# A change to a kernel

A Trainium2 kernel in Tile. Each change is traced through the code before it is run; then its result is given, and at the end why.

## The inputs

From the reference program:

~~~python
kernel_name = 'mk_prb_d1_jaxref_r4_e641d0'
_drawn_inputs = setup_inputs
def setup_inputs(seed: int=0):
    np.random.seed(seed)
    _w = jnp.asarray
    def _L0_attn_setup():
        import jax, jax.numpy as jnp
        import numpy as np
        B, S, H, NH = (1, 1024, 256, 16)
        DH = H // NH
        def _split_heads(x):
            b, s, h = x.shape
            return jnp.transpose(x.reshape(b, s, NH, DH), (0, 2, 1, 3))
        key = jax.random.key(seed)
        ks = jax.random.split(key, 9)
        sc = 0.02
        return {'queries': jax.random.normal(ks[0], (B, S, H), jnp.float32), 'keys': jax.random.normal(ks[1], (B, S, H), jnp.float32), 'values': jax.random.normal(ks[2], (B, S, H), jnp.float32), 'Wq_w': jax.random.normal(ks[3], (H, H), jnp.float32) * sc, 'Wq_b': jax.random.normal(ks[4], (H,), jnp.float32) * sc, 'Wk_w': jax.random.normal(ks[5], (H, H), jnp.float32) * sc, 'Wk_b': jax.random.normal(ks[6], (H,), jnp.float32) * sc, 'Wv_w': jax.random.normal(ks[7], (H, H), jnp.float32) * sc, 'Wv_b': jax.random.normal(ks[8], (H,), jnp.float32) * sc}
    _L0_attn_in = _L0_attn_setup()
    def _L0_ffn_setup():
        import jax, jax.numpy as jnp
        import numpy as np
        MAX_VAL = 100.0
        key = jax.random.key(seed)
        k1, k2, k3 = jax.random.split(key, 3)
        B, S, D_IN, D_OUT = (4, 2048, 256, 256)
        x = jax.random.normal(k1, (B, S, D_IN), dtype=jnp.float32)
        weights = jax.random.normal(k2, (D_OUT, D_IN), dtype=jnp.float32)
        scale = jnp.ones((D_OUT,), dtype=jnp.float32)
        bias = jax.random.normal(k3, (D_OUT,), dtype=jnp.float32)
        return {'x': x, 'weights': weights, 'scale': scale, 'bias': bias}
    _L0_ffn_in = _L0_ffn_setup()
    _d = {'L0_attn_queries': _L0_attn_in['queries'], 'L0_attn_keys': _L0_attn_in['keys'], 'L0_attn_values': _L0_attn_in['values'], 'L0_attn_Wq_w': _L0_attn_in['Wq_w'], 'L0_attn_Wq_b': _L0_attn_in['Wq_b'], 'L0_attn_Wk_w': _L0_attn_in['Wk_w'], 'L0_attn_Wk_b': _L0_attn_in['Wk_b'], 'L0_attn_Wv_w': _L0_attn_in['Wv_w'], 'L0_attn_Wv_b': _L0_attn_in['Wv_b'], 'L0_ffn_weights': _L0_ffn_in['weights'], 'L0_ffn_scale': _L0_ffn_in['scale'], 'L0_ffn_bias': _L0_ffn_in['bias']}
    _x0 = _d['L0_attn_queries']
    _d['L0_attn_queries'] = jax.random.normal(jax.random.fold_in(jax.random.key(seed), 1), (16, 1024, 256), dtype=_x0.dtype)
    del _x0
    return _d
def setup_inputs(seed=0):
    import zlib
    import numpy as np
    out = dict(_drawn_inputs(seed))
    spreads = {'L0_ffn_scale': (1.0, 0.2)}
    factors = {'L0_attn_keys': 8.0,
     'L0_attn_values': 8.0,
     'L0_attn_Wq_w': 8.0,
     'L0_attn_Wq_b': 8.0,
     'L0_attn_Wk_w': 8.0,
     'L0_attn_Wk_b': 55.889,
     'L0_attn_Wv_w': 8.0,
     'L0_attn_Wv_b': 64.0}
    for name, (base, spread) in spreads.items():
        noise = np.random.default_rng([zlib.crc32(name.encode()), seed]).standard_normal(out[name].shape)
        drawn = base * np.exp(spread * noise) if base else spread * noise
        out[name] = jnp.asarray(drawn.astype(out[name].dtype))
    for name, factor in factors.items():
        out[name] = (out[name] * factor).astype(out[name].dtype)
    return out
~~~

## The kernel

This version passes the check below. Lines that stand in the diff are not repeated here, as marked.

~~~python
from contextlib import ExitStack
import concourse.bass as bass
import concourse.tile as tile
from concourse import mybir
from concourse.masks import make_identity
from concourse._compat import with_exitstack
F32 = mybir.dt.float32
F32R = mybir.dt.float32r
AF = mybir.ActivationFunctionType
ALU = mybir.AluOpType
AX = mybir.AxisListType
# ... lines 12 to 19 stand in the diff
        self._tc, self._engine = tc, engine
    def __getattr__(self, name):
        method = getattr(self._engine, name)
        def call(*args, **kwargs):
            return self._tc.keep_in_program_order(method(*args, **kwargs))
        return call
@with_exitstack
def kernel_body(
    ctx: ExitStack,
    tc: tile.TileContext,
    x_in: bass.AP,
    keysT: bass.AP,
    valuesT: bass.AP,
    wqT: bass.AP,
    bq: bass.AP,
    wkT: bass.AP,
    bk: bass.AP,
    wvT: bass.AP,
    bv: bass.AP,
    wfT: bass.AP,
    fscale: bass.AP,
    fbias: bass.AP,
    out: bass.AP,
    NB: int,
):
    nc = tc.nc
    S = 1024
    H = 256
    NH = 16
    DH = 16
    HALF = 512
    NTT = S // P
    NG = NH // 4
    NHG = NB * NG * 2
    NSTEP = NHG * NTT
    RMAX = 3 * DH
    RALL = RMAX + 2
    cp = ctx.enter_context(tc.tile_pool(name="cp", bufs=1))
    ld = ctx.enter_context(tc.tile_pool(name="ld", bufs=2))
    wk = ctx.enter_context(tc.tile_pool(name="wk", bufs=2))
    pr_ = ctx.enter_context(tc.tile_pool(name="probs", bufs=10))
    dr = ctx.enter_context(tc.tile_pool(name="dr", bufs=2, space=DRAM))
    ps = ctx.enter_context(tc.tile_pool(name="ps", bufs=3, space=PSUM))
    psm = ctx.enter_context(tc.tile_pool(name="psm", bufs=2, space=PSUM))
    psa = ctx.enter_context(tc.tile_pool(name="psa", bufs=1, space=PSUM))
    pe = InOrder(tc, nc.tensor)
    ve = InOrder(tc, nc.vector)
    ac = InOrder(tc, nc.scalar)
    sy = InOrder(tc, nc.sync)
# ... lines 69 to 79 stand in the diff
        queue.dma_start(
# ... lines 81 to 207 stand in the diff
            jj = hb * 2 + j2
            n = 0
# ... lines 210 to 221 stand in the diff
            acc,
            fsc.unsqueeze(1).to_broadcast([P, 2, H]),
            ALU.mult,
        )
    def residual(b, e, xn, y):
        xt = x_tiles[b, e]
        po.tensor_tensor(y, y, fbi.unsqueeze(1).to_broadcast([P, 4, H]), ALU.add)
        po.tensor_scalar(y, y, -100.0, 100.0, ALU.max, ALU.min)
# ... lines 230 to 256 stand in the diff
    def run_due(step):
        for k in sorted(agenda):
            if k <= step:
                for fn, args in agenda.pop(k):
# ... lines 261 to 279 stand in the diff
            bx["y"] = wk.tile([P, 4, H], F32, name="y", bufs=1)
# ... lines 281 to 318 stand in the diff
        b, g = divmod(bg, NG)
        pr, jj = divmod(t, 4)
        if t == 0 and part == 0:
            mts[hg] = wk.tile([P, 2, 2, 4, 2], F32, name="mt")
        t_q = QB[b, g]
        mp = psm.tile([P, 2, HALF], F32, name="mp")
        for par in range(2):
# ... lines 326 to 337 stand in the diff
        m1 = wk.tile([P, 16], F32, name="m1")
        ve.tensor_reduce(m1, mt.rearrange("p a c j t -> p (a c j) t"), AX.X, ALU.max)
        return m1
    def c_path(hg, m1):
        bg, e = divmod(hg, 2)
        b, g = divmod(bg, NG)
        tp = ps.tile([16, P], F32, name="ps")
        pe.transpose(tp, m1, ident)
        ch = wk.tile([16, 2, P], F32R, name="ch")
        ac.mul(ch[:, 0], tp, -1.0)
# ... lines 348 to 363 stand in the diff
        bg, e = divmod(hg, 2)
        b, g = divmod(bg, NG)
        pr, par = divmod(j, 2)
# ... lines 367 to 374 stand in the diff
        pt = pr_.tile([P, HALF], F32, name="pt")
        ac.activation(pt, sp, AF.Exp, scale=0.25)
        probs[n, j] = pt
# ... lines 378 to 384 stand in the diff
                    probs.pop((n, j)),
                    start=(t == 0),
                    stop=(t == NTT - 1),
                    tile_position=(0, j * 32),
                )
    avs = {}
    numer = {}
    rzb = {}
    def av_evac(hg):
        bg, e = divmod(hg, 2)
        if e == 0:
            avs[bg] = wk.tile([P, S], F32, name="avs")
        ac.copy(
            avs[bg][:, e * HALF : (e + 1) * HALF].rearrange("q (p jj) -> q jj p", jj=4),
            avp.rearrange("q (jj p) -> q jj p", jj=4),
        )
    def norm_gather(bg):
        b, g = divmod(bg, NG)
        m, gp = divmod(g, 2)
        a = avs.pop(bg)
        if gp == 0:
            numer[b, m] = wk.tile([P, S], F32, name="numer", bufs=1)
            rzb[b, m] = wk.tile([P, S], F32, name="rzb", bufs=1)
        nt = numer[b, m]
        z = wk.tile([P, 32], F32, name="z")
        for j in range(4):
            sy.dma_start(
                z[j * 32 : (j + 1) * 32],
# ... lines 413 to 421 stand in the diff
        ve.reciprocal(rz, zs.pop(bg))
        rd = dr.tile([4, S], F32, name="rd")
        sy.dma_start(rd.rearrange("j (q s) -> (j q) s", s=32), rz)
        rds[bg] = rd
    def norm_bcast(bg):
        b, g = divmod(bg, NG)
# ... lines 428 to 544 stand in the diff
            return
        m_unit(k, part)
        if part == 1:
            if k % NTT == NTT - 1:
# ... lines 549 to 555 stand in the diff
    def a_next(n):
        if not 0 <= n < NSTEP:
            return
        av_unit(n)
# ... lines 560 to 581 stand in the diff
                c_next()
            elif c == "D":
                run_due(dd.pop(0))
    run_due(NSTEP + 100)
    assert not agenda
_INS = [
    "L0_attn_queries",
    "L0_attn_keys",
    "L0_attn_values",
    "L0_attn_Wq_w",
    "L0_attn_Wq_b",
    "L0_attn_Wk_w",
    "L0_attn_Wk_b",
    "L0_attn_Wv_w",
    "L0_attn_Wv_b",
    "L0_ffn_weights",
    "L0_ffn_scale",
    "L0_ffn_bias",
]
_TRANSPOSED = {
    "L0_attn_keys",
    "L0_attn_values",
    "L0_attn_Wq_w",
    "L0_attn_Wk_w",
# ... lines 606 to 611 stand in the diff
        args.append(
            nc.dram_tensor(name, a.shape, mybir.dt.from_np(a.dtype), kind="ExternalInput").ap()
        )
    args.append(
        nc.dram_tensor("out_0_dram", (nb, 1024, 256), F32, kind="ExternalOutput").ap()
    )
    with tile.TileContext(nc) as tc:
        kernel_body(tc, *args, nb)
def kernel(**inputs):
    import numpy as np
    import concourse.bacc as bacc
    from concourse.bass_utils import run_bass_kernel_spmd
    nc = bacc.Bacc("TRN2", target_bir_lowering=False, num_devices=1)
    arrays = {}
    for name in _INS:
# ... lines 627 to 632 stand in the diff
    return r.results[0]["out_0_dram"]
~~~

## The check

Each version is built for the chip and then run in the instruction-level simulator with its race detector on. The run must end, and the outputs must be finite and agree with the reference within bounds. A version can fail by a data race, a semaphore race, a deadlock, NaN or inf, wrong values, a read of memory that it has not written, or a refusal by the build. The simulator fills memory that was never written with NaN and refuses most reads of bytes that still belong to an earlier tile. Tile gives a tile its slot at its first write; tiles of one tag take their slots in the order in which the code first writes them, while other ready work may be reordered; a deadlock over slots is found when the kernel is built.

## Change 1, to the kernel above

~~~diff
--- before.py
+++ after.py
@@ -12,8 +12,10 @@
 PSUM = bass.MemoryType.PSUM
 DRAM = bass.MemoryType.DRAM
 P = 128
-LEAD = 12
-PATTERN = "DSASMSMSDCSASMSMS"
+LEAD = 10
+EXTRA = 4
+PATTERN = "DSMSMSSADCSMSMSSA"
+RAMP = "DSMSMSSADCSMSMSSMA"
 AV_LAG = 1
 class InOrder:
     def __init__(self, tc, engine):
@@ -69,11 +71,20 @@
     po = InOrder(tc, nc.gpsimd)
     ident = cp.tile([P, P], F32, name="ident")
     make_identity(nc, ident)
+    pick_z = cp.tile([P, 4 * DH], F32, name="pick_z")
+    pick_n = cp.tile([P, 4 * DH], F32, name="pick_n")
+    def make_picks():
+        cols = ident.rearrange("k (j r) -> k j r", r=32)
+        for t, src in (
+            (pick_z, cols[:, :, DH : DH + 1].to_broadcast([P, 4, DH])),
+            (pick_n, cols[:, :, 0:DH]),
+        ):
+            po.tensor_copy(t.rearrange("k (j d) -> k j d", d=DH), src)
     nhalf = cp.tile([P, 4], F32, name="nhalf")
     po.memset(nhalf, -0.5)
     def column(src, name):
         t = cp.tile([P, 2], F32, name=name)
-        ac.dma_start(t, src.rearrange("(m p) -> p m", p=P))
+        sy.dma_start(t, src.rearrange("(m p) -> p m", p=P))
         return t
     def load_x(b, e, queue):
         t = ld.tile([P, 4, H], F32, name="xres", bufs=4)
@@ -81,127 +92,176 @@
             t, x_in[b, e * HALF : (e + 1) * HALF, :].rearrange("(p jj) c -> p jj c", jj=4)
         )
         return t
-    def fetch_w(src, queue, name, bufs):
-        raw = wk.tile([P, 2, H], F32, name=name, bufs=bufs)
-        queue.dma_start(raw, src.rearrange("(k p) o -> p k o", p=P))
-        return raw
-    def split_w(raw, parts):
-        ve.tensor_copy(parts[0], raw)
-        ve.tensor_tensor(parts[1], raw, parts[0].bitcast(F32), ALU.subtract)
-        return parts
-    def fetch_T(src, e, queue, raw):
+    def fetch_w(src, raw):
+        sy.dma_start(raw, src.rearrange("(k p) o -> p k o", p=P))
+    def fetch_T(src, e, raw):
+        sy.dma_start(
+            raw, src.rearrange("(k p) s -> p k s", p=P)[:, :, e * HALF : (e + 1) * HALF]
+        )
+    def split(raw, hi, lo, hi_eng, lo_eng):
         for k in range(2):
-            queue.dma_start(raw[k], src[k * P : (k + 1) * P, e * HALF : (e + 1) * HALF])
-    def split_T(raw, hi, lo, lo_eng):
-        for k in range(2):
-            ac.copy(hi[k], raw[k])
-            lo_eng.tensor_tensor(lo[k], raw[k], hi[k].bitcast(F32), ALU.subtract)
+            (hi_eng.copy if hi_eng is ac else hi_eng.tensor_copy)(hi[k], raw[:, k])
+            lo_eng.tensor_tensor(lo[k], raw[:, k], hi[k].bitcast(F32), ALU.subtract)
         return hi, lo
     def halves(t):
         return [t[:, 0], t[:, 1]]
     def spare():
         t = pr_.tile([P, HALF], F32R, name="pt")
         return t
-    def spare_w():
-        return [spare().rearrange("p (k o) -> p k o", k=2) for _ in range(2)]
     PRODS = ((0, 0), (0, 1), (1, 0))
-    def proj_T(w, xT, bias, m, dst, fast):
+    def proj_T(w, xT, bias, m, dst, engs):
         acc = ps.tile([P, HALF], F32, name="ps")
         n = 0
         for a, c in PRODS:
             for k in range(2):
                 pe.matmul(
-                        acc,
-                        w[a][:, k, m * P : (m + 1) * P],
-                        xT[c][k],
-                        start=(n == 0),
-                        stop=(n == 5),
-                    )
+                    acc,
+                    w[a][k][:, m * P : (m + 1) * P],
+                    xT[c][k],
+                    start=(n == 0),
+                    stop=(n == 5),
+                )
                 n += 1
+        hi_eng, lo_eng = engs
         q32 = wk.tile([P, HALF], F32, name="q32")
         ac.activation(q32, acc, AF.Relu, bias=bias[:, m : m + 1])
-        if fast:
+        if hi_eng is ac:
             ac.activation(dst[:, 0], acc, AF.Relu, bias=bias[:, m : m + 1])
-            ve.tensor_tensor(dst[:, 1], q32, dst[:, 0].bitcast(F32), ALU.subtract)
+        elif hi_eng is ve:
+            ve.tensor_scalar(dst[:, 0], acc, bias[:, m : m + 1], 0.0, ALU.add, ALU.max)
         else:
-            po.tensor_copy(dst[:, 0], q32)
-            po.tensor_tensor(dst[:, 1], q32, dst[:, 0].bitcast(F32), ALU.subtract)
+            hi_eng.tensor_copy(dst[:, 0], q32)
+        lo_eng.tensor_tensor(dst[:, 1], q32, dst[:, 0].bitcast(F32), ALU.subtract)
     SEG_Q = (0, 1, 0)
     SEG_K = (0, 0, 1)
-    KB = cp.tile([P, NH // 2, 2, S], F32R, name="KB")
+    KB = cp.tile([P, 2, 2, 2, 2, 2, HALF], F32R, name="KB")
     V = cp.tile([P, NTT, NH, DH + 1], F32, name="V")
     avp = psa.tile([P, HALF], F32, name="avp")
-    QBS = [cp.tile([P, 2, S], F32R, name=f"QB{i}") for i in range(3)]
-    k_hl = dr.tile([2, H, S], F32, name="k_hl", bufs=1)
+    QBS = [cp.tile([P, 2, 2, HALF], F32R, name=f"QB{i}") for i in range(3)]
+    k_hl = dr.tile([2, 2, H, HALF], F32, name="k_hl", bufs=1)
     x_tiles = {}
-    def k_proj(e, m, fast=False):
-        kk = wk.tile([P, 2, HALF], F32R, name="qsp")
-        proj_T(WkT, kT[e], bkc, m, kk, fast)
+    def k_proj(e, m, engs=(po, po), stored=(0, 1)):
+        kk = wk.tile([P, 2, HALF], F32R, name="qsp", bufs=3)
+        proj_T(WkT, kT[e], bkc, m, kk, engs)
+        for h in stored:
+            hl_store(k_hl[:, e], kk, m, h)
+        return kk
+    def hl_store(dst, src, m, h):
+        r0 = m * P + h * 64
         sy.dma_start(
-            k_hl[:, m * P : (m + 1) * P, e * HALF : (e + 1) * HALF].rearrange("l p s -> p l s"),
-            kk.bitcast(F32),
-        )
-    def kb_load(m):
+            dst[:, r0 : r0 + 64].rearrange("l p s -> p l s"),
+            src[h * 64 : (h + 1) * 64].bitcast(F32),
+        )
+    def expand(dst, src, g, halves_, seg_of):
         for par in range(2):
+            r0 = g * 64 + par * 32
             for seg in range(3):
+                r = par * 64 + seg * DH
                 sy.dma_start(
-                    KB[
-                        par * 64 + seg * DH : par * 64 + (seg + 1) * DH,
-                        m * 4 : m * 4 + 4,
-                        par,
-                    ].bitcast(F32),
-                    k_hl[SEG_K[seg], m * P : (m + 1) * P].rearrange(
-                        "(hp par d) s -> par d hp s", par=2, d=DH
-                    )[par],
+                    dst(r, par).bitcast(F32),
+                    src[seg_of[seg], halves_, r0 : r0 + 32].rearrange(
+                        "e (d pr) s -> d e (pr s)", pr=2
+                    ),
                 )
-    def zero_rows(m):
-        for hp in range(m * 4, m * 4 + 4):
+    def kb_load(g, e0=0, e1=2):
+        def dst(r, par):
+            return KB[r : r + DH, par, g // 2, e0:e1, g % 2].rearrange(
+                "d e pr s -> d e (pr s)"
+            )
+        expand(dst, k_hl, g, slice(e0, e1), SEG_K)
+    def zero_rows(g):
+        for e in range(2):
             for par in range(2):
-                po.memset(KB[64 - par * 64 : 128 - par * 64, hp, par].bitcast(F32), 0.0)
-    def fill_pads():
-        ones = wk.tile([DH, S], F32, name="avs")
-        zeros = wk.tile([DH, S], F32, name="y", bufs=1)
-        po.memset(ones, 1.0)
-        po.memset(zeros, 0.0)
+                po.memset(
+                    KB[64 - par * 64 : 128 - par * 64, par, g // 2, e, g % 2].bitcast(F32), 0.0
+                )
+    def sel_tile(seg_of):
+        t = pr_.tile([P, 2, 2, P], F32R, name="pt")
+        ve.memset(t.bitcast(F32), 0.0)
+        cols = ident[:, 0:64].rearrange("k (par d pr) -> k par d pr", par=2, pr=2)
+        for pr in range(2):
+            for seg in range(3):
+                ve.tensor_copy(
+                    t[:, pr, seg_of[seg]].rearrange("k (par r) -> k par r", par=2)[
+                        :, :, seg * DH : (seg + 1) * DH
+                    ],
+                    cols[:, :, :, pr],
+                )
+        return t
+    def spread(sel, pr, hl):
+        acc = ps.tile([P, HALF], F32, name="ps")
+        for part in range(2):
+            pe.matmul(acc, sel[:, pr, part], hl[:, part], start=(part == 0), stop=(part == 1))
+        return acc
+    def k_spread(e, kk):
+        for pr in range(2):
+            acc = spread(sel_k, pr, kk)
+            ac.copy(KB[0:RMAX, 0, 0, e, 0, pr], acc[0:RMAX])
+            ve.tensor_copy(KB[64 : 64 + RMAX, 1, 0, e, 0, pr], acc[64 : 64 + RMAX])
+    def q_spread(qsp):
+        QB[0, 0] = QBS[0]
+        for pr in range(2):
+            acc = spread(sel_q, pr, qsp)
+            if pr == 0:
+                ac.copy(QBS[0][:, 0, pr], acc)
+            else:
+                ve.tensor_copy(QBS[0][:, 0, pr], acc)
+    def pad_tile(value):
+        t = pr_.tile([DH, HALF], F32, name="pt")
+        po.memset(t, value)
+        return t
+    def pad_keys(ones):
         for par in range(2):
-            r = par * 64 + RMAX
             sy.dma_start(
-                KB[r : r + DH, :, par].bitcast(F32),
-                ones.unsqueeze(1).to_broadcast([DH, NH // 2, S]),
+                KB[par * 64 + RMAX : (par + 1) * 64, par]
+                .rearrange("r m e g pr s -> r (m e g pr) s")
+                .bitcast(F32),
+                ones.unsqueeze(1).to_broadcast([DH, 16, HALF]),
             )
-            for qb in QBS:
-                sy.dma_start(
-                    qb[r : r + DH].bitcast(F32), zeros.unsqueeze(1).to_broadcast([DH, 2, S])
-                )
-    def ln_stats(b, e):
-        xt = x_tiles[b, e]
-        st = wk.tile([P, 4, 6], F32, name="bnst")
+    def pad_queries(i, zeros):
+        for par in range(2):
+            sy.dma_start(
+                QBS[i][par * 64 + RMAX : (par + 1) * 64]
+                .rearrange("r e pr s -> r (e pr) s")
+                .bitcast(F32),
+                zeros.unsqueeze(1).to_broadcast([DH, 4, HALF]),
+            )
+    def ln_stats(b, e, jj):
+        bx = boxes.setdefault((b, e), {})
+        if jj == 0:
+            bx["st"] = wk.tile([P, 4, 6], F32, name="bnst")
+        ve.bn_stats(bx["st"][:, jj], x_tiles[b, e][:, jj])
+    def ln_scale(b, e):
+        bx = boxes[b, e]
         mv = wk.tile([P, 4, 2], F32, name="bnmv")
         for jj in range(4):
-            ve.bn_stats(st[:, jj], xt[:, jj])
-        for jj in range(4):
-            ve.bn_aggr(mv[:, jj], st[:, jj])
+            ve.bn_aggr(mv[:, jj], bx["st"][:, jj])
         vpe = wk.tile([P, 4], F32, name="vpe")
         po.tensor_scalar(vpe, mv[:, :, 1], 1e-5, None, ALU.add)
         rs = wk.tile([P, 4], F32, name="rs")
         po.tensor_tensor(rs, vpe, nhalf, ALU.pow)
-        return mv, rs
-    def ln_apply(b, e, mv, rs, fast):
+        bx["ln"] = mv, rs
+    def ln_apply(b, e, mv, rs, eng):
         xt = x_tiles[b, e]
         xn = wk.tile([P, 4, H], F32, name="xn")
         for jj in range(4):
-            (ve if fast else po).tensor_scalar(
+            eng.tensor_scalar(
                 xn[:, jj], xt[:, jj], mv[:, jj, 0:1], rs[:, jj : jj + 1], ALU.subtract, ALU.mult
             )
         return xn
-    def transposed(xn, xT, k):
+    def transposed(xn, xT, k, hi_eng, lo_eng):
         tp = ps.tile([P, HALF], F32, name="ps")
         for jj in range(4):
-            pe.transpose(
-                    tp[:, jj * P : (jj + 1) * P], xn[:, jj, k * P : (k + 1) * P], ident
-                )
-        ac.copy(xT[:, 0, k], tp)
-        ve.tensor_tensor(xT[:, 1, k], tp, xT[:, 0, k].bitcast(F32), ALU.subtract)
+            pe.transpose(tp[:, jj * P : (jj + 1) * P], xn[:, jj, k * P : (k + 1) * P], ident)
+        src = tp
+        if lo_eng is po:
+            src = wk.tile([P, HALF], F32, name="q32")
+            ac.copy(src, tp)
+        if hi_eng is ac:
+            ac.copy(xT[:, 0, k], tp)
+        else:
+            hi_eng.tensor_copy(xT[:, 0, k], src)
+        lo_eng.tensor_tensor(xT[:, 1, k], src, xT[:, 0, k].bitcast(F32), ALU.subtract)
     def ffn(xT, y, hb):
         acc = ps.tile([P, 2, H], F32, name="ps")
         for j2 in range(2):
@@ -210,12 +270,12 @@
             for c in range(2):
                 for k in range(2):
                     pe.matmul(
-                            acc[:, j2],
-                            xT[:, c, k, jj * P : (jj + 1) * P],
-                            WfT[:, k],
-                            start=(n == 0),
-                            stop=(n == 3),
-                        )
+                        acc[:, j2],
+                        xT[:, c, k, jj * P : (jj + 1) * P],
+                        WfT[:, k],
+                        start=(n == 0),
+                        stop=(n == 3),
+                    )
                     n += 1
         ve.tensor_tensor(
             y[:, hb * 2 : hb * 2 + 2],
@@ -230,27 +290,12 @@
         po.tensor_tensor(xt, xt, xn, ALU.add)
         po.tensor_tensor(xt, xt, y, ALU.add)
     q_hl = {}
-    def q_store(b, e, m, qsp):
-        if b not in q_hl:
-            q_hl[b] = dr.tile([2, H, S], F32, name="q_hl")
-        sy.dma_start(
-            q_hl[b][:, m * P : (m + 1) * P, e * HALF : (e + 1) * HALF].rearrange("l p s -> p l s"),
-            qsp.bitcast(F32),
-        )
     QB = {}
-    def qb_load(b, g, e0, e1):
-        if (b, g) not in QB:
-            QB[b, g] = QBS[(b * NG + g) % 3]
-        t = QB[b, g]
-        c0, c1 = e0 * HALF, e1 * HALF
-        for par in range(2):
-            for seg in range(3):
-                sy.dma_start(
-                    t[par * 64 + seg * DH : par * 64 + (seg + 1) * DH, :, c0:c1].bitcast(F32),
-                    q_hl[b][SEG_Q[seg], g * 64 : (g + 1) * 64, c0:c1].rearrange(
-                        "(pr par d) s -> par d pr s", par=2, d=DH
-                    )[par],
-                )
+    def qb_load(b, g, e0=0, e1=2):
+        QB[b, g] = QBS[(b * NG + g) % 3]
+        def dst(r, par):
+            return QB[b, g][r : r + DH, e0:e1].rearrange("d e pr s -> d e (pr s)")
+        expand(dst, q_hl[b], g, slice(e0, e1), SEG_Q)
     agenda = {}
     def at(step, fn, *args):
         agenda.setdefault(step, []).append((fn, args))
@@ -261,19 +306,31 @@
                     fn(*args)
     boxes = {}
     def st_stats(b, e):
-        boxes[b, e] = {"ln": ln_stats(b, e)}
-    def st_apply(b, e, fast=False):
+        for jj in range(4):
+            ln_stats(b, e, jj)
+        ln_scale(b, e)
+    def st_apply(b, e, eng=po):
         bx = boxes[b, e]
-        bx["xn"] = ln_apply(b, e, *bx["ln"], fast)
+        bx["xn"] = ln_apply(b, e, *bx["ln"], eng)
         bx["xT"] = wk.tile([P, 2, 2, HALF], F32R, name="xT")
-    def st_trans(b, e, k):
-        transposed(boxes[b, e]["xn"], boxes[b, e]["xT"], k)
-    def st_proj(b, e, m, fast=False):
+    def st_trans(b, e, k, engs=(po, po)):
+        transposed(boxes[b, e]["xn"], boxes[b, e]["xT"], k, *engs)
+    def st_proj(b, e, m, engs=(po, po), stored=(0, 1)):
         xT = boxes[b, e]["xT"]
-        qsp = wk.tile([P, 2, HALF], F32R, name="qsp")
+        qsp = wk.tile([P, 2, HALF], F32R, name="qsp", bufs=3)
         parts = [[xT[:, c, k] for k in range(2)] for c in range(2)]
-        proj_T(WqT, parts, bqc, m, qsp, fast)
-        q_store(b, e, m, qsp)
+        proj_T(WqT, parts, bqc, m, qsp, engs)
+        if b not in q_hl:
+            q_hl[b] = dr.tile([2, 2, H, HALF], F32, name="q_hl")
+        for h in stored:
+            hl_store(q_hl[b][:, e], qsp, m, h)
+        boxes[b, e]["qsp", m] = qsp
+        return qsp
+    def st_store(b, e, m):
+        sy.dma_start(
+            q_hl[b][:, e, m * P : (m + 1) * P].rearrange("l p s -> p l s"),
+            boxes[b, e].pop(("qsp", m)).bitcast(F32),
+        )
     def st_ffn(b, e, hb):
         bx = boxes[b, e]
         if hb == 0:
@@ -281,38 +338,35 @@
         ffn(bx["xT"], bx["y"], hb)
     def st_res(b, e):
         residual(b, e, boxes[b, e]["xn"], boxes[b, e]["y"])
-    def v_split(e):
-        parts = QBS[1 + e].rearrange("p a (k s) -> p a k s", k=2)
-        vT.append(split_T(v_raw[e], halves(parts[:, 0]), halves(parts[:, 1]), ve))
-    vT = []
-    def vprep(e):
+    v32s = {}
+    def vprep(e, hb):
         vt = vT[e]
-        for hb in range(2):
-            acc = ps.tile([P, 2, H], F32, name="ps")
-            for j2 in range(2):
-                tt = hb * 2 + j2
-                n = 0
-                for c, a in PRODS:
-                    for k in range(2):
-                        pe.matmul(
-                                acc[:, j2],
-                                vt[c][k][:, tt * P : (tt + 1) * P],
-                                WvT[a][:, k],
-                                start=(n == 0),
-                                stop=(n == 5),
-                            )
-                        n += 1
-            v32 = wk.tile([P, 2, H], F32, name="q32")
-            ac.copy(v32, acc)
-            po.tensor_tensor(v32, v32, bvr.unsqueeze(1).to_broadcast([P, 2, H]), ALU.add)
-            t0 = e * 4 + hb * 2
-            po.tensor_scalar(
-                V[:, t0 : t0 + 2, :, 0:DH],
-                v32.rearrange("p t (h d) -> p t h d", d=DH),
-                0.0,
-                None,
-                ALU.max,
-            )
+        acc = ps.tile([P, 2, H], F32, name="ps")
+        for j2 in range(2):
+            tt = hb * 2 + j2
+            n = 0
+            for c, a in PRODS:
+                for k in range(2):
+                    pe.matmul(
+                        acc[:, j2],
+                        vt[c][k][:, tt * P : (tt + 1) * P],
+                        WvT[a][k],
+                        start=(n == 0),
+                        stop=(n == 5),
+                    )
+                    n += 1
+        v32 = wk.tile([P, 2, H], F32, name="q32")
+        ac.copy(v32, acc)
+        po.tensor_tensor(v32, v32, bvr.unsqueeze(1).to_broadcast([P, 2, H]), ALU.add)
+        t0 = e * 4 + hb * 2
+        v32s[t0] = v32
+    def vrelu(e, hb):
+        t0 = e * 4 + hb * 2
+        ac.activation(
+            V[:, t0 : t0 + 2, :, 0:DH],
+            v32s.pop(t0).rearrange("p t (h d) -> p t h d", d=DH),
+            AF.Relu,
+        )
     def m_unit(nm, part):
         hg, t = divmod(nm, NTT)
         bg, e = divmod(hg, 2)
@@ -326,12 +380,12 @@
             r0 = par * 64
             pe.matmul(
                     mp[:, par],
-                    t_q[r0 : r0 + RMAX, pr, e * HALF + jj * P : e * HALF + (jj + 1) * P],
-                    KB[r0 : r0 + RMAX, g * 2 + pr, par, part * HALF : (part + 1) * HALF],
+                    t_q[r0 : r0 + RMAX, e, pr, jj * P : (jj + 1) * P],
+                    KB[r0 : r0 + RMAX, par, g // 2, part, g % 2, pr],
                     start=True,
                     stop=True,
                 )
-        ve.tensor_reduce(mts[hg][:, pr, :, jj, part], mp, AX.X, ALU.max)
+        ve.tensor_reduce(mts[hg][:, :, pr, jj, part], mp, AX.X, ALU.max)
     mts = {}
     def row_max(hg):
         mt = mts.pop(hg)
@@ -348,16 +402,15 @@
         ve.scalar_tensor_tensor(
             ch[:, 1], tp, -1.0, ch[:, 0].bitcast(F32), ALU.mult, ALU.subtract
         )
-        cd = dr.tile([2, 4, HALF], F32, name="cd")
-        sy.dma_start(cd.rearrange("l j (jj p) -> (j jj) l p", p=P), ch.bitcast(F32))
-        t_q = QB[b, g]
         for par in range(2):
-            sy.dma_start(
-                t_q[par * 64 + RMAX : par * 64 + RALL, :, e * HALF : (e + 1) * HALF].bitcast(
-                    F32
-                ),
-                cd.rearrange("l (pr par) s -> par l pr s", par=2)[par],
-            )
+            for part in range(2):
+                row = par * 64 + RMAX + part
+                sy.dma_start(
+                    QB[b, g][row : row + 1, e]
+                    .rearrange("o pr (jj p) -> o (pr jj) p", p=P)
+                    .bitcast(F32),
+                    ch[par * 8 : (par + 1) * 8, part].bitcast(F32),
+                )
     probs = {}
     def s_unit(n, j):
         hg, t = divmod(n, NTT)
@@ -367,8 +420,8 @@
         sp = ps.tile([P, HALF], F32, name="ps")
         pe.matmul(
                 sp,
-                KB[:, g * 2 + pr, par, t * P : (t + 1) * P],
-                QB[b, g][:, pr, e * HALF : (e + 1) * HALF],
+                KB[:, par, g // 2, t // 4, g % 2, pr, (t % 4) * P : (t % 4 + 1) * P],
+                QB[b, g][:, e, pr],
                 start=True,
                 stop=True,
             )
@@ -378,7 +431,7 @@
     def av_unit(n):
         hg, t = divmod(n, NTT)
         g = (hg // 2) % NG
-        for j in range(4):
+        for j in reversed(range(4)):
             pe.matmul(
                     avp[j * 32 : j * 32 + DH + 1],
                     V[:, t, g * 4 + j, :],
@@ -413,9 +466,8 @@
                 a[j * 32 + DH : j * 32 + DH + 1].rearrange("o (q s) -> o q s", s=32),
             )
         for j in range(4):
-            sy.dma_start(
-                nt[gp * 64 + j * DH : gp * 64 + (j + 1) * DH], a[j * 32 : j * 32 + DH]
-            )
+            r = gp * 64 + j * DH
+            sy.dma_start(nt[r : r + DH], a[j * 32 : j * 32 + DH])
         zs[bg] = z
     def norm_recip(bg):
         rz = wk.tile([P, 32], F32, name="rz")
@@ -428,117 +480,170 @@
         m, gp = divmod(g, 2)
         zt, rd = rzb[b, m], rds.pop(bg)
         for j in range(4):
-            sy.dma_start(
-                zt[gp * 64 + j * DH : gp * 64 + (j + 1) * DH],
-                rd[j : j + 1, :].to_broadcast([DH, S]),
-            )
-    def norm_finish(b, m):
-        nt, zt = numer.pop((b, m)), rzb.pop((b, m))
-        xt = x_tiles.pop((b, m)).rearrange("p jj c -> p (jj c)")
-        po.tensor_tensor(nt, nt, zt, ALU.mult)
-        po.tensor_tensor(nt, nt, xt, ALU.add)
-        sy.dma_start(
-            out[b, m * HALF : (m + 1) * HALF, :].rearrange("(p jj) c -> p (jj c)", jj=4), nt
-        )
+            r = gp * 64 + j * DH
+            sy.dma_start(zt[r : r + DH], rd[j : j + 1].to_broadcast([DH, S]))
+    def norm_finish(b, m, r0, r1):
+        nt, zt, xt = numer[b, m], rzb[b, m], x_tiles[b, m].rearrange("p jj c -> p (jj c)")
+        rows = slice(r0, r1)
+        po.tensor_tensor(nt[rows], nt[rows], zt[rows], ALU.mult)
+        po.tensor_tensor(nt[rows], nt[rows], xt[rows], ALU.add)
+        sy.dma_start(out_rows(b, m)[rows], nt[rows])
+    def out_rows(b, m):
+        return out[b, m * HALF : (m + 1) * HALF, :].rearrange("(p jj) c -> p (jj c)", jj=4)
     def normalize(n, bg):
         b, g = divmod(bg, NG)
         at(n + 1, norm_gather, bg)
         at(n + 4, norm_recip, bg)
         at(n + 6, norm_bcast, bg)
-        if g % 2 == 1:
-            at(n + 9, norm_finish, b, g // 2)
+        if bg == NB * NG - 2:
+            at(n + 9, norm_finish, b, g // 2, 0, 64)
+        elif g % 2 == 1:
+            at(n + 9, norm_finish, b, g // 2, 0, P)
+    def last_half(bg, e):
+        b, g = divmod(bg, NG)
+        m = g // 2
+        nt, zt, xt = numer[b, m], rzb[b, m], x_tiles[b, m].rearrange("p jj c -> p (jj c)")
+        zp = ps.tile([P, HALF], F32, name="ps")
+        np_ = ps.tile([P, HALF], F32, name="ps")
+        a = avs[bg][:, e * HALF : (e + 1) * HALF]
+        pe.matmul(zp[64:P], pick_z, a, start=True, stop=True)
+        pe.matmul(np_[64:P], pick_n, a, start=True, stop=True)
+        for c0, eng in ((0, po), (H, ve)):
+            cols = slice(e * HALF + c0, e * HALF + c0 + H)
+            y, z, x = nt[64:P, cols], zt[64:P, cols], xt[64:P, cols]
+            ve.reciprocal(z, zp[64:P, c0 : c0 + H])
+            ve.tensor_tensor(y, np_[64:P, c0 : c0 + H], z, ALU.mult)
+            eng.tensor_tensor(y, y, x, ALU.add)
+            sy.dma_start(out_rows(b, m)[64:P, cols], y)
     zs, rds = {}, {}
     ve.memset(avp, 1.0)
-    zero_rows(0)
-    x_tiles[0, 0] = load_x(0, 0, sy)
-    wk_raw = fetch_w(wkT, ac, "q32", 2)
+    def pair(name, bufs=2, dtype=F32):
+        t = wk.tile([P, 2, HALF], dtype, name=name, bufs=bufs)
+        return t
     k_raw = []
     for e in range(2):
-        raw = wk.tile([P, 2, HALF], F32, name="xn")
-        k_raw.append(halves(raw))
-    fetch_T(keysT, 0, sy, k_raw[0])
+        raw = ld.tile([P, 2, HALF], F32, name="xres", bufs=4)
+        k_raw.append(raw)
+    x_tiles[0, 0] = load_x(0, 0, sy)
+    wk_raw = wk.tile([P, 2, H], F32, name="q32")
+    wq_raw = wk.tile([P, 2, H], F32, name="q32")
+    fetch_w(wkT, wk_raw)
+    fetch_T(keysT, 0, k_raw[0])
     bkc = column(bk, "bkc")
+    fetch_w(wqT, wq_raw)
     bqc = column(bq, "bqc")
-    fetch_T(keysT, 1, sy, k_raw[1])
-    wq_raw = fetch_w(wqT, ac, "q32", 2)
-    x_tiles[0, 1] = load_x(0, 1, ac)
-    v_raw = []
-    for name in ("numer", "rzb"):
-        raw = wk.tile([P, 2, HALF], F32, name=name, bufs=1)
-        v_raw.append(halves(raw))
-    fetch_T(valuesT, 0, ac, v_raw[0])
-    wv_raw = fetch_w(wvT, ac, "y", 1)
-    fetch_T(valuesT, 1, ac, v_raw[1])
+    fetch_T(keysT, 1, k_raw[1])
+    v_raw = [pair("numer", 1), pair("rzb", 1)]
+    fetch_T(valuesT, 0, v_raw[0])
+    wv_raw = wk.tile([P, 2, H], F32, name="avs")
+    fetch_w(wvT, wv_raw)
+    x_tiles[0, 1] = load_x(0, 1, sy)
+    wk_parts = wk.tile([P, 2, 2, H], F32R, name="y", bufs=1)
+    wv_parts = wk.tile([P, 2, 2, H], F32R, name="avs")
+    wq_parts = cp.tile([P, 2, 2, H], F32R, name="WqT")
+    bvr = cp.tile([P, H], F32, name="bvr")
+    def parts_of(t):
+        return halves(t[:, 0]), halves(t[:, 1])
+    sel_k = sel_tile((0, 0, 1))
+    sel_q = sel_tile((0, 1, 0))
+    ones, zeros = pad_tile(1.0), pad_tile(0.0)
+    vT = []
+    def v_split(e, hi_eng, lo_eng):
+        vT.append(
+            split(v_raw[e], [spare(), spare()], [spare(), spare()], hi_eng, lo_eng)
+        )
+    st_stats(0, 0)
+    WkT = split(wk_raw, *parts_of(wk_parts), ac, ve)
+    kT = [split(k_raw[0], *parts_of(QBS[2]), ac, ve)]
+    st_apply(0, 0, ve)
+    WqT = split(wq_raw, *parts_of(wq_parts), ac, ve)
+    kk0 = k_proj(0, 0, (ac, ve), ())
+    st_trans(0, 0, 0, (ac, ve))
+    st_trans(0, 0, 1, (ac, ve))
+    k_spread(0, kk0)
+    sy.dma_start(bvr, bv.unsqueeze(0).to_broadcast([P, H]))
+    fetch_T(valuesT, 1, v_raw[1])
+    kT.append(split(k_raw[1], *parts_of(QBS[1]), ac, ve))
+    qsp0 = st_proj(0, 0, 0, (ac, ve), ())
+    kk1 = k_proj(1, 0, (ac, ve), ())
+    q_spread(qsp0)
+    k_spread(1, kk1)
+    hl_store(k_hl[:, 0], kk0, 0, 1)
+    hl_store(k_hl[:, 1], kk1, 0, 1)
+    hl_store(q_hl[0][:, 0], qsp0, 0, 1)
+    WvT = split(wv_raw, *parts_of(wv_parts), po, po)
+    st_stats(0, 1)
+    st_apply(0, 1, po)
+    v_split(0, ac, po)
+    po.memset(V[:, :, :, DH : DH + 1], 1.0)
     fsc = cp.tile([P, H], F32, name="fsc")
     fbi = cp.tile([P, H], F32, name="fbi")
-    bvr = cp.tile([P, H], F32, name="bvr")
-    ac.dma_start(bvr, bv.unsqueeze(0).to_broadcast([P, H]))
-    WkT = split_w(wk_raw, spare_w())
-    kT = [split_T(k_raw[0], [spare(), spare()], [spare(), spare()], ve)]
-    st_stats(0, 0)
-    zero_rows(1)
-    po.memset(V[:, :, :, DH : DH + 1], 1.0)
-    kT.append(split_T(k_raw[1], [spare(), spare()], [spare(), spare()], ve))
-    k_proj(0, 0, True)
-    st_apply(0, 0, True)
-    k_proj(1, 0, True)
-    kb_load(0)
-    WqT = split_w(wq_raw, [cp.tile([P, 2, H], F32R, name=f"WqT{a}") for a in range(2)])
-    st_trans(0, 0, 0)
-    st_trans(0, 0, 1)
-    st_stats(0, 1)
-    st_proj(0, 0, 0, True)
-    qb_load(0, 0, 0, 1)
-    st_apply(0, 1, True)
-    v_split(0)
-    st_trans(0, 1, 0)
-    st_trans(0, 1, 1)
-    wv_parts = wk.tile([P, 2, 2, H], F32R, name="avs")
-    WvT = split_w(wv_raw, halves(wv_parts))
-    st_proj(0, 1, 0, True)
-    qb_load(0, 0, 1, 2)
-    v_split(1)
-    vprep(0)
-    vprep(1)
     WfT = cp.tile([P, 2, H], F32R, name="WfT")
-    def late_loads():
-        wf_raw = wk.tile([P, 2, H], F32, name="q32")
-        sy.dma_start(wf_raw, wfT.rearrange("(k p) o -> p k o", p=P))
-        wf_s = wk.tile([P, 2, H], F32, name="q32")
-        ve.tensor_scalar(wf_s, wf_raw, 0.0, 2.0, ALU.is_ge, ALU.mult)
-        ve.tensor_scalar(WfT, wf_s, -1.0, None, ALU.add)
+    wf = []
+    def ffn_loads():
+        raw = wk.tile([P, 2, H], F32, name="avs")
+        fetch_w(wfT, raw)
+        wf.append(raw)
         for t, src in ((fsc, fscale), (fbi, fbias)):
             sy.dma_start(t, src.unsqueeze(0).to_broadcast([P, H]))
+    def ffn_signs():
+        w = wf[0]
+        po.tensor_scalar(w, w, 0.0, 2.0, ALU.is_ge, ALU.mult)
+        po.tensor_scalar(WfT, w, -1.0, None, ALU.add)
     L0 = -LEAD
-    at(L0 + 2, k_proj, 0, 1)
-    at(L0 + 3, fill_pads)
-    at(L0 + 4, k_proj, 1, 1)
-    at(L0 + 5, kb_load, 1)
-    at(1, late_loads)
-    at(3, st_proj, 0, 0, 1)
-    at(5, st_proj, 0, 1, 1)
-    at(7, st_ffn, 0, 0, 0)
-    at(9, st_ffn, 0, 0, 1)
-    at(10, st_res, 0, 0)
+    at(L0, kb_load, 1)
+    at(L0 + 2, st_trans, 0, 1, 0, (ac, po))
+    at(L0 + 2, st_trans, 0, 1, 1, (ac, po))
+    at(L0 + 3, pad_keys, ones)
+    at(L0 + 3, pad_queries, 0, zeros)
+    at(L0 + 4, st_proj, 0, 1, 0, (ac, po))
+    at(L0 + 4, qb_load, 0, 0, 1, 2)
+    at(L0 + 4, zero_rows, 0)
+    at(L0 + 5, v_split, 1, ac, po)
+    at(L0 + 6, ffn_loads)
+    at(L0 + 6, zero_rows, 1)
+    at(0, vrelu, 0, 0)
+    at(1, vrelu, 0, 1)
+    at(1, vprep, 1, 0)
+    at(1, vprep, 1, 1)
+    at(2, vrelu, 1, 0)
+    at(3, vrelu, 1, 1)
+    at(0, pad_queries, 1, zeros)
+    at(6, pad_queries, 2, zeros)
+    at(3, k_proj, 0, 1)
+    at(4, kb_load, 2)
+    at(5, kb_load, 3)
+    at(6, st_proj, 0, 0, 1)
+    at(8, st_proj, 0, 1, 1)
+    at(-1, ffn_signs)
+    at(10, st_ffn, 0, 0, 0)
+    at(12, st_ffn, 0, 0, 1)
+    at(13, st_res, 0, 0)
+    at(-2, zero_rows, 2)
     at(16, st_ffn, 0, 1, 0)
     at(18, st_ffn, 0, 1, 1)
     at(19, st_res, 0, 1)
+    at(2, zero_rows, 3)
+    at(60, make_picks)
     def fetch_x(b, e):
         x_tiles[b, e] = load_x(b, e, sy)
     def begin_batch(b):
         n0 = (b - 1) * 64
         for e in range(2):
-            n = n0 + (9 if b == 1 else 4) + (16 if b == 1 else 18) * e
-            at(n, fetch_x, b, e)
-            at(n + 3, st_stats, b, e)
-            at(n + 4, st_apply, b, e)
-            at(n + 8, st_trans, b, e, 0)
-            at(n + 9, st_trans, b, e, 1)
-            at(n + 11, st_proj, b, e, 0)
-            at(n + 13, st_proj, b, e, 1)
-            at(n + 15, st_ffn, b, e, 0)
-            at(n + 17, st_ffn, b, e, 1)
-            at(n + 18, st_res, b, e)
+            n = n0 + (11 if b == 1 else 4) + 18 * e
+            at(n - 2, fetch_x, b, e)
+            for jj in range(4):
+                at(n + 2 + jj, ln_stats, b, e, jj)
+            at(n + 6, ln_scale, b, e)
+            at(n + 6, st_apply, b, e)
+            at(n + 11, st_trans, b, e, 0)
+            at(n + 12, st_trans, b, e, 1)
+            for m in range(2):
+                at(n + 16 + 2 * m, st_proj, b, e, m, (po, po), ())
+                at(n + 18 + 2 * m, st_store, b, e, m)
+            at(n + 19, st_ffn, b, e, 0)
+            at(n + 21, st_ffn, b, e, 1)
+            at(n + 22, st_res, b, e)
     pend = {}
     def m_next(k, part):
         if k >= NSTEP:
@@ -549,7 +654,7 @@
                 pend[k // NTT] = row_max(k // NTT)
             nxt = k // 16 + 1
             if k % 16 == 11 and nxt < NB * NG:
-                qb_load(nxt // NG, nxt % NG, 0, 2)
+                qb_load(nxt // NG, nxt % NG)
     def c_next():
         for hg in list(pend):
             c_path(hg, pend.pop(hg))
@@ -560,22 +665,36 @@
         if n % NTT == NTT - 1:
             hg = n // NTT
             av_evac(hg)
-            if hg % 2 == 1:
+            if hg >= NHG - 2:
+                at(n + 1, last_half, hg // 2, hg % 2)
+            elif hg % 2 == 1:
                 normalize(n, hg // 2)
-    for n0 in range(-LEAD, NSTEP + AV_LAG, 2):
-        if 0 <= n0 < NSTEP - 64 and n0 % 64 == 0:
+    units = iter([(k, part) for k in range(NSTEP) for part in range(2)])
+    def m_token():
+        unit = next(units, None)
+        if unit:
+            m_next(*unit)
+    for k in range(LEAD):
+        run_due(k - LEAD)
+        m_token()
+        c_next()
+        m_token()
+    vprep(0, 0)
+    vprep(0, 1)
+    k_proj(1, 1, (ac, po))
+    for n0 in range(0, NSTEP + AV_LAG, 2):
+        if n0 < NSTEP - 64 and n0 % 64 == 0:
             begin_batch(n0 // 64 + 1)
-        ms = [(n0 + LEAD + i // 2, i % 2) for i in range(4)]
-        ss = [(n0 + i // 4, i % 4) for i in range(8)]
+        ss = [(n0 + i // 4, 3 - i % 4) for i in range(8)]
         aa = [n0 - AV_LAG, n0 + 1 - AV_LAG]
         dd = [n0, n0 + 1]
-        for c in PATTERN:
+        for c in RAMP if n0 < 2 * EXTRA else PATTERN:
             if c == "S":
                 n, j = ss.pop(0)
-                if 0 <= n < NSTEP:
+                if n < NSTEP:
                     s_unit(n, j)
             elif c == "M":
-                m_next(*ms.pop(0))
+                m_token()
             elif c == "A":
                 a_next(aa.pop(0))
             elif c == "C":
@@ -606,6 +725,12 @@
     "L0_attn_Wv_w",
     "L0_ffn_weights",
 }
+_PERMUTED = {
+    "L0_attn_Wq_w": (4, 1, 2, 2, 16),
+    "L0_attn_Wq_b": (4, 1, 2, 2, 16),
+    "L0_attn_Wk_w": (4, 1, 2, 2, 16),
+    "L0_attn_Wk_b": (4, 1, 2, 2, 16),
+}
 def build(nc, arrays, nb):
     args = []
     for name, a in arrays.items():
@@ -627,6 +752,10 @@
         a = np.asarray(inputs[name])
         if name in _TRANSPOSED:
             a = a.reshape(a.shape[-2:]).T
+        if name in _PERMUTED:
+            r = a.reshape(a.shape[:-1] + _PERMUTED[name])
+            r = np.moveaxis(r, (-2, -1, -4, -3), (-4, -3, -2, -1))
+            a = r.reshape(a.shape)
         arrays[f"in_{name}_dram"] = np.ascontiguousarray(a)
     build(nc, arrays, arrays["in_L0_attn_queries_dram"].shape[0])
     r = run_bass_kernel_spmd(nc, [arrays], core_ids=[0])
~~~

### Trace

1. The diff, hunk by hunk.
 - Constants: `LEAD` 10, `EXTRA`, `PATTERN`, `RAMP`.
 - `pick_z`, `pick_n`: new `cp` tiles.
 - Loads and `split`: all on `sy`; `proj_T` takes engine pairs and keeps a `q32` tile.
 - Layouts: `KB` [P,2,2,2,2,2,512], `QBS` [P,2,2,512], `k_hl`/`q_hl` [2,2,H,512]; `expand`, `kb_load`, `zero_rows`, `pad_*`.
 - `sel_tile`, `spread`, `k_spread`, `q_spread`: tags `pt`, `ps`.
 - `ln_stats`, `ln_scale`, `transposed`: may use `q32`.
 - `vprep` split from `vrelu`, with `v32` in tag `q32`.
 - `m_unit`, `c_path`, `s_unit` indices; `av_unit` order reversed.
 - `norm_finish` by rows, `last_half` at the tail.
 - Prologue, agenda, main loop with `m_token`, and `_PERMUTED` on the host.

2. Permutation. `(4, 1, 2, 2, 16)` is (g, 1, pr, par, d), since `pr, par = divmod(j, 2)`. The moveaxis gives (g, par, d, 1, pr), so a row within a group is par*32 + d*2 + pr. `expand` takes `r0 = g * 64 + par * 32` and splits `(d pr)`, which agrees. In `sel_tile`, `ident[:, 0:64]` as `(par d pr)` gives the same row, placed at column par*64 + seg*16 + d. Segments are (0,1,0) for queries and (0,0,1) for keys in both paths. Indices close.

3. Row maxima. `mts[hg][:, :, pr, jj, part]` is written with `mp` of shape [P, par, 512], so the flattened row is par*8 + pr*4 + jj. `ch[par * 8 : (par + 1) * 8, part]` goes to `(pr jj) p` of row par*64+48+part. Consistent.

4. Padding and zero rows. `pad_keys` at -7, `zero_rows(0)` at -6 and `zero_rows(1)` at -4 precede the first `s_unit` of groups 0 and 1 (steps 0 and 16). `zero_rows(2)` at -2 and `zero_rows(3)` at 2 precede steps 32 and 48. `pad_queries` 0, 1, 2 run at -7, 0 and 6, before the corresponding `c_path`. No unwritten row is found.

5. Does `QBS` still hold `kT` when queries arrive? `kT[1]` lies in `QBS[1]`; its last reader is `k_proj(1, 1, ...)` before the main loop. `qb_load(0, 1)` fires at k = 11, part 1, and the prelude consumes units only to k = 9, so it comes later. `kT[0]` in `QBS[2]` is last read by `k_proj(0, 1)` at step 3, before `pad_queries(2)` at 6. Closed.

6. Tag `pt`, 10 slots, handed out from a free pool. `sel_k`, `sel_q`, `ones`, `zeros` and four spares make 8. `v_split(1)` at -5 adds four after both selectors are finished: `ones`, `zeros` and 8 spares fit. At step 0, `zeros` and `vT[1]` hold 5, and four probabilities make 9. `vprep(1, *)` at step 1 frees four before the next four. Afterwards at most 8 probabilities plus `zeros`. Closed.

7. Tag `xres`, 4 slots: `x00`, two `k_raw`, `x01`. `fetch_x(1, 0)` at 9 takes a slot freed by the key split. `x20` at 66 follows `norm_finish(0, 0)` at 40. Closed. Tag `y`, one slot: `wk_parts` is last used at step 3, and `st_ffn` first writes at 10. Closed.

8. Tag `q32`, from pool `wk` with `bufs=2`. No `q32` call overrides that: `wk_raw`, `wq_raw`, `q32 = wk.tile([P, HALF], F32, name="q32")` and `v32 = wk.tile([P, 2, H], F32, name="q32")`. The two raw tiles are consumed by `split` before the first projection, and each earlier projection or transpose finishes with its `q32` through instructions issued immediately after it.
 The new feature is that `v32` outlives its routine: `v32s[t0] = v32`, and the last read is in `vrelu`, `ac.activation(..., v32s.pop(t0)...)`.

9. Order around step 0, by hand. The prelude runs `run_due(k - LEAD)` for k = 0..9, that is steps -10..-1. `at(0, vrelu, 0, 0)` is not due. Then:
 - `vprep(0, 0)`: `ac.copy(v32, acc)` takes one `q32` slot, held until `vrelu(0, 0)`.
 - `vprep(0, 1)`: takes the second slot, held until `vrelu(0, 1)`.
 - `k_proj(1, 1, (ac, po))`: `proj_T` allocates a third `q32`, first written by `ac.activation(q32, acc, AF.Relu, ...)`.
 - main loop, n0 = 0, first letter `D`: `run_due(0)` issues `vrelu(0, 0)` on `ac`.

10. Can the third `q32` get a slot? Both slots are occupied by `v32` tiles whose remaining reader is a `vrelu` activation. The first of these is issued on `ac` after the `k_proj` activation. `ac = InOrder(tc, nc.scalar)` passes every instruction through `self._tc.keep_in_program_order(...)`, so the scalar engine may not run `vrelu(0, 0)` ahead of it. The Trainium skill's ScalarE material likewise describes that engine's queue as strict FIFO, so the engine itself offers no escape at run time.
 The cycle is: `k_proj` activation waits for a slot; the slot waits for `vrelu(0, 0)`; `vrelu(0, 0)` waits for the `k_proj` activation.

11. Could something break the cycle? First writes of one tag follow code order, so the third `q32` cannot be served before the two `v32`. A free pool does not help, as neither slot is free. `vrelu` has no other caller: the agenda entries at 0, 1, 2 and 3 are the only ones. The `k_proj` call has `engs=(ac, po)`, and the `q32` write is unconditionally on `ac`. The wait is not satisfiable on any schedule.

12. The other `vrelu` places for comparison: at step 1 the agenda order is `vrelu(0, 1)`, `vprep(1, 0)`, `vprep(1, 1)`, with both slots free by then. At step 3 `vrelu(1, 1)` precedes `k_proj(0, 1)`. Those are sound; only the projection before the loop is misplaced.

13. The tail, briefly. `last_half` runs at NSTEP-8 and NSTEP. `numer` and `rzb` for the last m are created by `norm_gather` of the preceding group at NSTEP-16. `pick_z` and `pick_n` are made at step 60. Unused rows of `avs` are finite because of `ve.memset(avp, 1.0)`. `zp[64:P]` and `np_[64:P]` are in separate `ps` tiles, and each `tensor_tensor` has only one PSUM input. `po` touches only SBUF there. No fault found. `avs` slots: `wv_parts` is freed at step 1, and the `ffn_loads` tile at -1, before the first two evacuations.

14. Weighing. Layouts, padding, `pt`, `xres` and the tail close. The third `q32` before the loop requires a slot that only a later instruction of the same ordered engine can release; this is certain, and the builder meets it during slot allocation. No operand refusal was found that would come sooner. The forecast is a deadlock found at build.

Verdict before the run: it deadlocks (chance of passing: 4 in 100).

### Result

The version deadlocked.

~~~text
DeadlockException: Deadlock detected!
Tile q32_503 (needed by I-504, InstActivation from kernel.py::26) is waiting for a slot of tag 'q32' (without tag= or offset=, a tile's tag is its name) of pool 'wk' (bufs=2); all of that tag's slots are held by q32_476, q32_492.
Tile ps_528 (needed by I-529, InstMatmult from kernel.py::26) is waiting for a slot of tag 'ps' (without tag= or offset=, a tile's tag is its name) of pool 'ps' (bufs=3); all of that tag's slots are held by ps_496, ps_512, ps_520.
If the tiles on a line above must be live at the same time, raise bufs= for their tag or give some of them another tag.
  line 760, in kernel: build(nc, arrays, arrays["in_L0_attn_queries_dram"].shape[0])
  line 743, in build: with tile.TileContext(nc) as tc:
~~~

## Trying a fix

Steps 9 and 10 found it: q32_503 is the tile of `k_proj(1, 1, (ac, po))`, q32_476 and q32_492 the two `v32` tiles; ps_528 only queues behind it. The repair writes the projection's `q32` before either `v32`, needing no third slot.

~~~diff
--- before.py
+++ after.py
@@ -680,7 +680,7 @@
         c_next()
         m_token()
+    k_proj(1, 1, (ac, po))
     vprep(0, 0)
     vprep(0, 1)
-    k_proj(1, 1, (ac, po))
     for n0 in range(0, NSTEP + AV_LAG, 2):
         if n0 < NSTEP - 64 and n0 % 64 == 0:
~~~

The projection's `q32` is now read and released by `po` before the loop, whatever `vrelu` does. The next write of the tag, `vprep(1, 0)` at step 1, follows both releasing `vrelu` calls. `kT[1]` is still read before `QBS[1]` receives queries, and `vT[0]` is still read before the first probabilities. The counts of `pt`, `ps` and `qsp` close by hand; a fault later in this large rewrite, a race or a value, remains the main risk. Chance of passing: 80 in 100.

The patched version passed the check.

The passing run confirms that the new order breaks the slot cycle and that no second fault lay behind it for this check; the patched version was not run on a chip. The patch cures the fault by the order of the calls alone. It gives up only the place of `k_proj(1, 1, (ac, po))` after the two `vprep` calls. A tag of its own for `v32` would be another place to mend only if the SBUF for its slots were given up elsewhere.

## Why change 1 failed

The deciding rule joins two things. A slot of a tag is given again only after the last reader of the tile that holds it, which the message's slot wait reflects. Instructions issued through `InOrder` keep their order, which the kernel's code sets. Before the change, `vprep` wrote each `v32` and read it for the last time in its own body, so no later first write of `q32` preceded that read.

On a chip. The build stops while the instructions are being ordered, so no program exists and nothing reaches a chip.

The trace in hindsight. The forecast was right, and by the real cause: steps 9 and 10 decided it. The pass of the patched version, which changed only the order of three calls, bears them out.

Step 1 is false where it puts `split` on `sy`: only the loads are there, and `split` runs on the engines passed to it. It is also false where it says that `ln_stats` and `ln_scale` may use `q32`: of the three routines in that line only `transposed` can, and step 8 leaves that tile out of its list of `q32` calls. In step 10 the strict FIFO of ScalarE's queue is what the Trainium skill states in its PSUM and TensorE pages; the cycle does not depend on it, since the build stops on the program order alone.

The first run confirmed step 11's statement that neither slot was free. It could not test the tally of `pt` in step 6 or the layouts of steps 2 to 4; the passing run agrees with them as a whole and tests none alone. The trace did not foresee the blocked `ps` tag, a consequence that went away with the cycle.

To carry over. When a change splits a routine so that a pooled tile outlives it, count every later first write of that tag before the deferred read. If every slot is held by a tile whose last read is ordered after the waiting write, here by one program-ordered engine, no slot can ever be released.
